# A change to a kernel

A Trainium2 kernel in raw Bass. Each change is traced through the code before it is run; then its result is given, and at the end why.

## The inputs

From the reference program:

~~~python
kernel_name = 'mk_seq_preln_d1_jaxref_r8_e2c8a8'
~~~

The reference program's inputs, by name, type and shape:

~~~text
L0_attn_x: float32 [8, 256, 128]
L0_attn_Wqkv: float32 [3072, 128]
L0_attn_bqkv: float32 [3072]
L0_attn_Wout: float32 [128, 1024]
L0_attn_bout: float32 [128]
L0_attn_rel_k_emb: float32 [129, 64]
L0_attn_rel_v_emb: float32 [129, 64]
L0_attn_alphas_raw: float32 [3, 16]
L0_ffn_base_w: float32 [128, 128]
L0_ffn_base_b: float32 [128]
L0_ffn_lora_A: float32 [128, 8]
L0_ffn_lora_B: float32 [8, 8, 128]
L0_ffn_router_w: float32 [8, 128]
L0_ffn_router_b: float32 [8]
~~~

## The kernel

This version passes the check below. Parts that the changes do not touch are left out, as marked.

~~~python
import numpy as np
import concourse.bass as bass
from concourse import mybir
from contextlib import ExitStack
def preln_attention_ffn(nc: bass.Bass, x_d, wqkv_d, bqkv_d, wout_d, bout_d, relk_d, relv_d, relvc_d, alphas_d,
                        wffn_d, bffn_d, lorab_d, out_d):
    f32, bf16 = mybir.dt.float32, mybir.dt.bfloat16
    ALU, ACT = mybir.AluOpType, mybir.ActivationFunctionType
    AX = mybir.AxisListType
    B, N, DIM = x_d.shape
    P = 128
    VOCAB, DH = relv_d.shape
    MAXREL = (VOCAB - 1) // 2
    NP = wqkv_d.shape[1] // (3 * P)
    ORDER = alphas_d.shape[1] // NP
    TOPK = 32
    ROUNDS = TOPK // 8
    SCALE = DH ** -0.5
    E_ = 8
    R_ = lorab_d.shape[0] // E_
    SCALING = 16 / R_
    EPS = 1e-5
    T = N // P
    TILES = B * T
    PAIRS = B * NP
    HEADS = 2 * PAIRS
    LOW = -3.0e38
    STEEP = 2.0 ** 64
    WIN = 192
    FILL = MAXREL - 1
    DYN = P + FILL
    ROW = 2 * DYN + P
    LEFT = MAXREL
    AROW = 2 * WIN + 2 * MAXREL
    FFN = DIM + E_ + R_
    DRING = 4
    band_d = [nc.dram_tensor(f"band_scratch{i}", (P, 2 * ROW), f32).ap() for i in range(2)]
    diag_d = [nc.dram_tensor(f"diag_scratch{i}", (P, AROW), f32).ap() for i in range(DRING)]
    ctx = ExitStack()
    with ctx:
        def sb(name, shape, dt=f32):
            return ctx.enter_context(nc.sbuf_tensor(name, shape, dt))
        def sem(name):
            return ctx.enter_context(nc.semaphore(name))
        ident = sb("ident", [P, P])
        ones = sb("ones", [P, P])
# ... lines 47 to 66 left out
        stats = sb("stats", [P, TILES, 6])
        mv = sb("mv", [P, TILES, 2])
        std = sb("std", [P, TILES])
        rstd = sb("rstd", [P, TILES])
        xn = sb("xn", [P, TILES, DIM])
        xnT = sb("xnT", [P, B * N])
# ... lines 73 to 76 left out
        skew = [sb(f"skew{i}", [P, 2, T, WIN]) for i in range(2)]
        s_sb = [sb(f"s_sb{i}", [P, T, N]) for i in range(4)]
        top8 = [sb(f"top8_{i}", [P, T, TOPK]) for i in range(2)]
        work = [sb(f"work{t}", [P, 2, N]) for t in range(T)]
        pen = [sb(f"pen{i}", [P, T, N]) for i in range(2)]
        nmax = [sb(f"nmax{i}", [P, T]) for i in range(2)]
        limit = [sb(f"limit{i}", [P, T]) for i in range(2)]
        rsum = [sb(f"rsum{i}", [P, T]) for i in range(2)]
        rinv = [sb(f"rinv{i}", [P, T]) for i in range(2)]
        a_sb = [sb(f"a_sb{i}", [P, T, N]) for i in range(3)]
        aT = [sb(f"aT{i}", [P, 2, T, N]) for i in range(4)]
        clip = [sb(f"clip{i}", [P, 2, T, MAXREL]) for i in range(2)]
        diag = [sb(f"diag{i}", [P, 2, T, P]) for i in range(2)]
        diagT = [sb(f"diagT{i}", [P, 2, T, P]) for i in range(2)]
        r1T = [sb(f"r1T{i}", [P, N]) for i in range(3)]
        r2T = [sb(f"r2T{i}", [P, N]) for i in range(2)]
        r3T = [sb(f"r3T{i}", [P, N]) for i in range(2)]
        rows = [sb(f"rows{i}", [P, 2, T, P]) for i in range(2)]
        y_sb, yn, ynT, o_sb = x_sb, xn, xnT, xn
        ffn = sb("ffn", [P, TILES, FFN])
        warm = sb("warm", [P, 1])
        shift = sb("shift", [P, TILES])
        lmax = sb("lmax", [P, TILES])
        gate = sb("gate", [P, TILES, E_])
        gsum = sb("gsum", [P, TILES])
        ginv = sb("ginv", [P, TILES])
        gbf = sb("gbf", [P, TILES, E_], bf16)
        z_sb = sb("z_sb", [P, TILES, E_, R_])
        zT = sb("zT", [P, B, P])
        def pb(name):
            return ctx.enter_context(nc.psum_tensor(name, [P, 512], f32))
        ps_qk, ps_p0, ps_p1, ps_s0, ps_s1, ps_a, ps_d, ps_y = (
            pb(n) for n in ("ps_qk", "ps_p0", "ps_p1", "ps_s0", "ps_s1", "ps_a", "ps_d", "ps_y"))
        ps_p, ps_s = [ps_p0, ps_p1], [ps_s0, ps_s1]
        ps_v, ps_r1, ps_r2, ps_r3, ps_rows = ps_qk, ps_d, ps_p1, ps_p0, ps_d
        ps_x = [ps_s0, ps_s1, ps_s0, ps_s1, ps_y]
        ps_f = [ps_s0, ps_s1, ps_s0, ps_s1, ps_s0, ps_s1, ps_s0, ps_p0]
        ps_z = [ps_qk, ps_a, ps_d]
        ps_l = [ps_s0, ps_s1, ps_qk, ps_a, ps_p0, ps_p1]
        x_in = [sem(f"x_in{g}") for g in range(TILES // 4)]
# ... lines 117 to 127 left out
        s_ready, s_saved, s_added = sem("s_ready"), sem("s_saved"), sem("s_added")
        top_step, nmax_done = sem("top_step"), sem("nmax_done")
        limit_done, ramp_done, pen_added = sem("limit_done"), sem("ramp_done"), sem("pen_added")
        exp_done, rinv_done, normed = sem("exp_done"), sem("rinv_done"), sem("normed")
        diag_out = [sem(f"diag_out{i}") for i in range(DRING)]
        diag_in = [sem(f"diag_in{i}") for i in range(DRING)]
# ... lines 134 to 137 left out
        r1_saved, r2_saved, r3_saved = sem("r1_saved"), sem("r2_saved"), sem("r3_saved")
        rows_ready, rows_saved = sem("rows_ready"), sem("rows_saved")
        proj_done, y_done, y_stats = sem("proj_done"), sem("y_done"), sem("y_stats")
        std2_done, yn_done, ynT_ready, ynT_saved = sem("std2_done"), sem("yn_done"), sem("ynT_ready"), sem("ynT_saved")
        f_ready, f_saved = sem("f_ready"), sem("f_saved")
        lmax_done, gate_exp = sem("lmax_done"), sem("gate_exp")
        z_done, zT_ready, zT_saved = sem("z_done"), sem("zT_ready"), sem("zT_saved")
# ... lines 145 to 148 left out
        def on(p):
            return 0 <= p < PAIRS
        def past(p):
            return min(p + 1, PAIRS)
        def reach(eng, semaphore, value):
            if value > 0:
                eng.wait_ge(semaphore, value)
        def ring(eng, semaphores, i):
            if i >= 0:
                eng.wait_ge(semaphores[i % len(semaphores)], 16 * (i // len(semaphores) + 1))
        SLOTS = range(-3, PAIRS + 4)
        MADE = 1 + 1 + 1 + 4 + 1 + 1 + 1
        DONE = TILES - T
        GROUPS = TILES // 4
        @block.sync
        def _(sp):
# ... lines 165 to 182 left out
            def load_wout():
                for dst, src in ((wout[:], wout_d.rearrange("(h p) n -> p h n", p=P)), (bout[:], bout_d.to_broadcast([P, DIM]))):
                    sp.dma_start(dst, src).then_inc(wout_in, 16)
                for i in range(DRING):
                    dst = bass.AP(diag_d[i].tensor, 0, [[AROW, P], [LEFT + 2 * WIN, 2], [1, LEFT]])
                    sp.dma_start(dst, zeros[:, 0:2 * LEFT].rearrange("p (h c) -> p h c", h=2)).then_inc(scratch_zero, 16)
            def load_ffn():
                for dst, src in ((wffn[:], wffn_d), (bffn[:, 0:DIM + E_], bffn_d.to_broadcast([P, DIM + E_])),
                                 (lorab[0:E_ * R_, :], lorab_d), (lorab[E_ * R_:P, :], lorab_d)):
                    sp.dma_start(dst, src).then_inc(ffn_in, 16)
            def send_a(g):
                sp.wait_ge(normed, T * (g + 1))
                if g < DRING:
                    sp.wait_ge(scratch_zero, 16 * (2 + DRING))
                ring(sp, diag_in, g - DRING)
                src = bass.AP(a_sb[g % 3][:].tensor, 0, [[T * N, P], [N + MAXREL, T], [1, WIN]])
                dst = bass.AP(diag_d[g % DRING].tensor, LEFT, [[AROW, P], [WIN, T], [1, WIN]])
                sp.dma_start(dst, src).then_inc(diag_out[g % DRING], 16)
            def fetch_diagonals(g):
                p = g // 2
                ring(sp, diag_out, g)
                reach(sp, g_ready, p - 1)
                src = bass.AP(diag_d[g % DRING].tensor, 0, [[AROW + 1, P], [LEFT + WIN + 1, T], [1, P]])
                sp.dma_start(diag[p % 2][:, g % 2, :, :], src).then_inc(diag_in[g % DRING], 16)
# ... lines 207 to 239 left out
        def _(pool):
            nc.gpsimd.memset(ones[:], 1.0).then_inc(made, 1)
            nc.gpsimd.memset(zeros[:], 0.0).then_inc(made, 1)
            pool.wait_ge(made, 2)
            nc.gpsimd.affine_select(out=ident[:], in_=ones[:], compare_op=ALU.is_equal, fill=0.0, base=0,
                                    pattern=[[-1, P]], channel_multiplier=1).then_inc(made, 1)
            for h in range(2):
                nc.gpsimd.affine_select(out=mask[:, h, 0, :], in_=ones[:, 0:MAXREL], compare_op=ALU.is_ge, fill=0.0,
                                        base=-1, pattern=[[1, MAXREL]], channel_multiplier=-1).then_inc(made, 1)
                nc.gpsimd.affine_select(out=mask[:, h, 1, :], in_=ones[:, 0:MAXREL], compare_op=ALU.is_ge, fill=0.0,
                                        base=-1 - MAXREL, pattern=[[-1, MAXREL]], channel_multiplier=1).then_inc(made, 1)
            pool.wait_ge(made, 7)
            nc.gpsimd.tensor_scalar(mask[:, :, 1, :], mask[:, :, 1, :], -1.0, 1.0, ALU.mult, ALU.mult).then_inc(made, 1)
            nc.gpsimd.memset(bffn[:, DIM + E_:FFN], 0.0).then_inc(made, 1)
            nc.gpsimd.memset(warm[:], 1.0).then_inc(made, 1)
            def add_skew(g):
                p = g // 2
                ring(pool, skew_in, g)
                pool.wait_ge(s_saved, g + 1)
                near = bass.AP(s_sb[g % 4][:].tensor, 0, [[T * N, P], [N + MAXREL, T], [1, WIN]])
                nc.gpsimd.tensor_tensor(near, near, skew[p % 2][:, g % 2, :, :], ALU.add).then_inc(s_added, 1)
            def negative_max(g):
                pool.wait_ge(top_step, 14 * g + 2)
                reach(pool, exp_done, T * (g - 1))
                nc.gpsimd.tensor_scalar(nmax[g % 2][:], top8[g % 2][:, :, 0], -1.0, 1.0, ALU.mult,
                                        ALU.mult).then_inc(nmax_done, 1)
            def scale_limit(g):
                pool.wait_ge(top_step, 14 * (g + 1))
                reach(pool, ramp_done, T * (g - 1))
                nc.gpsimd.tensor_scalar(limit[g % 2][:], top8[g % 2][:, :, TOPK - 1], STEEP, 1.0, ALU.mult,
                                        ALU.mult).then_inc(limit_done, 1)
            def fill_band(p):
                pool.wait_ge(band_saved, 2 * (p + 1))
                edges = bass.AP(band[p % 2][:].tensor, FILL, [[2 * T * DYN, P], [T * DYN, 2], [2 * P - 1, 2], [0, FILL]])
                beyond = bass.AP(band[p % 2][:].tensor, 0, [[2 * T * DYN, P], [T * DYN, 2], [FILL + 2 * P, 2], [1, FILL]])
                nc.gpsimd.tensor_scalar(beyond, edges, 1.0, 1.0, ALU.mult, ALU.mult).then_inc(band_filled, 1)
            def add_penalty(g):
                pool.wait_ge(ramp_done, T * (g + 1))
                nc.gpsimd.tensor_tensor(s_sb[g % 4][:], s_sb[g % 4][:], pen[g % 2][:], ALU.subtract).then_inc(pen_added, 1)
            def normalise(g):
                pool.wait_ge(rinv_done, g + 1)
                for t in range(T):
                    nc.gpsimd.tensor_scalar(a_sb[g % 3][:, t, :], a_sb[g % 3][:, t, :], rinv[g % 2][:, t:t + 1], 1.0,
                                            ALU.mult, ALU.mult).then_inc(normed, 1)
            def clip_block(p):
                pool.wait_ge(t_saved, 2 * p + 2)
                reach(pool, r1_ready, 2 * (p - 1))
                src = bass.AP(aT[p % 4][:].tensor, MAXREL, [[2 * T * N, P], [T * N, 2], [N + MAXREL, T], [1, MAXREL]])
                nc.gpsimd.tensor_tensor(clip[p % 2][:], src, mask[:], ALU.mult).then_inc(clipped, 1)
            def slot(q):
                if on(q - 1):
                    scale_limit(2 * q - 1)
                if on(q - 2):
                    clip_block(q - 2)
                if on(q):
                    negative_max(2 * q)
                if on(q - 1):
                    add_penalty(2 * q - 1)
                if on(q + 2):
                    fill_band(q + 2)
                if on(q):
                    add_skew(2 * q + 1)
                if on(q - 1):
                    normalise(2 * q - 1)
                if on(q):
                    scale_limit(2 * q)
                    negative_max(2 * q + 1)
                    add_penalty(2 * q)
                if on(q + 1):
                    add_skew(2 * q + 2)
                if on(q):
                    normalise(2 * q)
            def scale_wout(i):
                pool.wait_ge(alpha_done, 1)
                pool.wait_ge(wout_in, 16 * 2)
                nc.gpsimd.tensor_tensor(wk[:, i, :, :], wout[:], al[:, :, i:i + 1].to_broadcast([P, NP, DIM]),
                                        ALU.mult).then_inc(wk_done, 1)
            def add_bout(g):
                pool.wait_ge(xn_done, TILES)
                nc.gpsimd.tensor_tensor(x_sb[:, 4 * g:4 * g + 4, :], x_sb[:, 4 * g:4 * g + 4, :],
                                        bout[:].unsqueeze(1).to_broadcast([P, 4, DIM]), ALU.add).then_inc(xb_done, 1)
            def second_normal(a, e):
                for i in range(a, e):
                    nc.gpsimd.tensor_scalar(yn[:, i, :], y_sb[:, i, :], rstd[:, i:i + 1], shift[:, i:i + 1], ALU.mult,
                                            ALU.add).then_inc(yn_done, 1)
            def add_base(i, a, e):
                pool.wait_ge(f_saved, e // T)
                pool.wait_ge(y_done, e // T)
                nc.gpsimd.tensor_tensor(y_sb[:, a:e, :], y_sb[:, a:e, :], ffn[:, a:e, 0:DIM], ALU.add).then_inc(by_done, 1)
            for q in range(-3, PAIRS - 1):
                slot(q)
                if 1 <= q <= ORDER:
                    scale_wout(q - 1)
                if ORDER < q <= ORDER + GROUPS:
                    add_bout(q - ORDER - 1)
            q = PAIRS - 1
            scale_limit(2 * q - 1)
            clip_block(q - 2)
            negative_max(2 * q)
            add_penalty(2 * q - 1)
            add_skew(2 * q + 1)
            normalise(2 * q - 1)
            scale_limit(2 * q)
            negative_max(2 * q + 1)
            add_penalty(2 * q)
            pool.wait_ge(y_stats, 2)
            second_normal(0, 4)
            normalise(2 * q)
            scale_limit(2 * q + 1)
            clip_block(q - 1)
            add_penalty(2 * q + 1)
            second_normal(4, 8)
            normalise(2 * q + 1)
            second_normal(8, DONE)
            clip_block(q)
            for i, (a, e) in enumerate(((0, 4), (4, 8), (8, DONE), (DONE, TILES))):
                add_base(i, a, e)
        @block.scalar
        def _(act):
            for dst, src, semaphore in ((relk[0:DH, :], relk_d, relk_in), (relk[DH:P, :], relk_d, relk_in),
                                        (bqkv[:], bqkv_d.rearrange("p (h c) -> p h c", h=NP), cols_in)):
                act.dma_start(dst, src).then_inc(semaphore, 16)
            act.wait_ge(var_done, 1)
            nc.scalar.activation(std[:, 0:4], mv[:, 0:4, 1], ACT.Sqrt).then_inc(std_done, 1)
            def save_xnT(g):
                act.wait_ge(xnT_ready, g + 1)
                nc.scalar.copy(xnT[:, g * 4 * P:(g + 1) * 4 * P], ps_y[:]).then_inc(xnT_saved, 1)
            def save_aT(g):
                p = g // 2
                act.wait_ge(t_ready, g + 1)
                reach(act, r3_ready, 2 * (p - 3))
                nc.scalar.copy(aT[p % 4][:, g % 2, :, :].rearrange("p c n -> p (c n)"), ps_a[:]).then_inc(t_saved, 1)
            def ramp(g):
                act.wait_ge(limit_done, g + 1)
                reach(act, pen_added, g - 1)
                for t in range(T):
                    nc.scalar.activation(pen[g % 2][:, t, :], s_sb[g % 4][:, t, :], ACT.Relu, bias=limit[g % 2][:, t:t + 1],
                                         scale=-STEEP).then_inc(ramp_done, 1)
            def exponent(g):
                act.wait_ge(pen_added, g + 1)
                act.wait_ge(nmax_done, g + 1)
                reach(act, t_ready, g - 2)
                ring(act, diag_out, g - 3)
                reach(act, rinv_done, g - 1)
                for t in range(T):
                    nc.scalar.activation(a_sb[g % 3][:, t, :], s_sb[g % 4][:, t, :], ACT.Exp, bias=nmax[g % 2][:, t:t + 1],
                                         scale=1.0, accum_out=rsum[g % 2][:, t:t + 1]).then_inc(exp_done, 1)
            def save_queries(p):
# ... lines 388 to 400 left out
            def save_band(p):
                for h in range(2):
                    ring(act, band_out, 2 * p + h - 4)
                    act.wait_ge(p_ready, 2 * p + h + 1)
                    nc.scalar.copy(band[p % 2][:, h, FILL:FILL + 2 * P], ps_p[h][:, 0:2 * P]).then_inc(band_saved, 1)
            def save_scores(p):
                for h in range(2):
                    act.wait_ge(s_ready, 2 * p + h + 1)
                    reach(act, exp_done, T * (2 * p + h - 3))
                    nc.scalar.copy(s_sb[(2 * p + h) % 4][:].rearrange("p t n -> p (t n)"), ps_s[h][:]).then_inc(s_saved, 1)
            def save_diagonals(p):
                act.wait_ge(g_ready, p + 1)
                reach(act, r1_ready, 2 * (p - 1))
                nc.scalar.copy(diagT[p % 2][:].rearrange("p h t n -> p (h t n)"), ps_d[:]).then_inc(g_saved, 1)
            def save_values(p):
                act.wait_ge(v_ready, p + 1)
                reach(act, r1_ready, 2 * (p - 1))
                nc.scalar.copy(v_sb[p % 2][:].rearrange("p t d -> p (t d)"), ps_v[:, 0:N]).then_inc(v_saved, 1)
            def save_first(p):
                hp = p % NP
                act.wait_ge(r1_ready, 2 * p + 2)
                reach(act, proj_done, p - 2)
                for t in range(T):
                    nc.scalar.activation(r1T[p % 3][:, t * P:(t + 1) * P], ps_r1[:, t * P:(t + 1) * P], ACT.Identity,
                                         bias=rcol[:, hp, t:t + 1], scale=1.0).then_inc(r1_saved, 1)
            def save_second(p):
                act.wait_ge(r2_ready, 2 * p + 2)
                reach(act, proj_done, p - 1)
                nc.scalar.copy(r2T[p % 2][:], ps_r2[:, 0:N]).then_inc(r2_saved, 1)
            def save_third(p):
                act.wait_ge(r3_ready, 2 * p + 2)
                reach(act, proj_done, p - 1)
                nc.scalar.copy(r3T[p % 2][:], ps_r3[:, 0:N]).then_inc(r3_saved, 1)
            def save_rows(q):
                i = q - 2
                a, e = (0 if on(q - 2) else 1), (2 if on(q - 3) else 1)
                act.wait_ge(rows_ready, i + 1)
                reach(act, r2_ready, 2 * (i - 1))
                reach(act, r3_ready, 2 * (i - 2))
                nc.scalar.copy(rows[i % 2][:, a:e, :, :].rearrange("p r t d -> p (r t d)"),
                               ps_rows[:, a * N:e * N]).then_inc(rows_saved, 1)
            def slot(q):
# ... lines 443 to 465 left out
                if on(q - 1):
                    save_aT(2 * q - 1)
                    save_values(q - 1)
                if on(q - 2):
                    save_rows(q)
            def root(a, e):
                nc.scalar.activation(std[:, a:e], mv[:, a:e, 1], ACT.Sqrt).then_inc(std2_done, 1)
            def save_ynT(g, a, e):
                act.wait_ge(ynT_ready, g + 1)
                nc.scalar.copy(ynT[:, a * P:e * P], ps_x[g][:, 0:(e - a) * P]).then_inc(ynT_saved, 1)
            def gate_weights(i, a, e):
                act.wait_ge(lmax_done, i + 1)
                nc.scalar.activation(gate[:, a:e, :], gate[:, a:e, :], ACT.Exp).then_inc(gate_exp, 1)
            def save_zT(i, a, e):
                act.wait_ge(zT_ready, i + 1)
                nc.scalar.mul(zT[:, a:e, :].rearrange("p b n -> p (b n)"), ps_z[i][:, 0:(e - a) * P],
                              SCALING).then_inc(zT_saved, 1)
# ... lines 483 to 485 left out
            act.wait_ge(var_done, 2)
            nc.scalar.activation(std[:, 4:TILES], mv[:, 4:TILES, 1], ACT.Sqrt).then_inc(std_done, 1)
            for q in (-2, -1):
                save_band(q + 2)
                if on(q + 1):
                    save_scores(q + 1)
                save_queries(q + 3)
            act.wait_ge(late_in, 16 * 8)
            nc.scalar.activation(al[:], al[:], ACT.Exp, scale=-1.0).then_inc(alpha_exp, 1)
            act.wait_ge(relv_done, 2 * T + 1)
            for q in range(0, PAIRS):
                slot(q)
                if 0 <= q < GROUPS - 1:
                    save_xnT(q + 1)
                if q == PAIRS - 2:
                    act.wait_ge(y_stats, 1)
                    root(0, DONE)
            q = PAIRS
            ramp(2 * q - 1)
            save_aT(2 * q - 2)
            save_diagonals(q - 2)
            save_ynT(0, 0, 4)
            save_ynT(1, 4, 8)
            exponent(2 * q - 1)
            save_second(q - 3)
            save_third(q - 4)
            save_first(q - 2)
            save_ynT(2, 8, 12)
            save_ynT(3, 12, DONE)
            save_values(q - 1)
            save_aT(2 * q - 1)
            save_rows(q)
            save_second(q - 2)
            save_third(q - 3)
            save_diagonals(q - 1)
            save_first(q - 1)
            save_rows(q + 1)
            save_second(q - 1)
            save_third(q - 2)
            gate_weights(0, 0, DONE)
            save_rows(q + 2)
            nc.scalar.activation(warm[:, 0:1], warm[:, 0:1], ACT.Sqrt).then_inc(warmed, 1)
            save_third(q - 1)
            save_zT(0, 0, 4)
            save_zT(1, 4, B - 1)
            act.wait_ge(y_stats, 3)
            root(DONE, TILES)
            act.wait_ge(warmed, 1)
            nc.scalar.activation(warm[:, 0:1], warm[:, 0:1], ACT.Exp).then_inc(warmed, 1)
            save_ynT(4, DONE, TILES)
            gate_weights(1, DONE, TILES)
            save_zT(2, B - 1, B)
        @block.vector
        def _(dve):
            steps = [0]
            def own(ins):
                steps[0] += 1
                ins.then_inc(dve_p, 1)
                dve.wait_ge(dve_p, steps[0])
            def moments(a, e):
                for i in range(a, e):
                    if i % 4 == 0:
                        dve.wait_ge(x_in[i // 4], 16)
                    nc.vector.bn_stats(stats[:, i, :], x_sb[:, i, :]).then_inc(row_stats, 1)
                for i in range(a, e):
                    dve.wait_ge(row_stats, a + i + 1)
                    nc.vector.bn_aggr(mv[:, i, :], stats[:, i, :]).then_inc(row_stats, 1)
                dve.wait_ge(row_stats, 2 * e)
                nc.vector.tensor_scalar(mv[:, a:e, 1], mv[:, a:e, 1], EPS, None, ALU.add).then_inc(var_done, 1)
            def normal_rows(a, e):
                own(nc.vector.reciprocal(rstd[:, a:e], std[:, a:e]))
                for i in range(a, e):
                    nc.vector.tensor_scalar(xn[:, i, :], x_sb[:, i, :], mv[:, i, 0:1], rstd[:, i:i + 1],
                                            ALU.subtract, ALU.mult).then_inc(xn_done, 1)
            moments(0, 4)
            dve.wait_ge(std_done, 1)
            normal_rows(0, 4)
            dve.wait_ge(relk_in, 32)
            own(nc.vector.tensor_scalar(relkt[:, 0, :], relk[:, 0:P], relk[:, P:VOCAB], None, ALU.subtract))
            nc.vector.tensor_scalar(relkt[:, 1, :], relk[:, 1:VOCAB], relk[:, 0:1], None, ALU.subtract).then_inc(relk_done, 1)
            dve.wait_ge(cols_in, 16)
            nc.vector.tensor_scalar(kcol[:], bqkv[:, :, 1], SCALE, None, ALU.mult).then_inc(cols_done, 1)
            moments(4, TILES)
            dve.wait_ge(std_done, 2)
            normal_rows(4, TILES)
            dve.wait_ge(late_in, 16 * 8)
            for t in range(T):
                nc.vector.tensor_scalar(rcol[:, :, t], bqkv[:, :, 2], relvc[:, t:t + 1], None, ALU.add).then_inc(relv_done, 1)
                nc.vector.tensor_tensor(relv[:, t, :], relv[:, t, :], edge[:, t, :], ALU.subtract).then_inc(relv_done, 1)
            nc.vector.tensor_tensor(clipv[:], edge[:, 1, :], edge[:, 0, :], ALU.subtract).then_inc(relv_done, 1)
            STEPS = T * (2 * ROUNDS - 1)
            def divide(g):
                dve.wait_ge(exp_done, T * (g + 1))
                reach(dve, normed, T * (g - 1))
                nc.vector.reciprocal(rinv[g % 2][:], rsum[g % 2][:]).then_inc(rinv_done, 1)
            def top(g):
                m, s = top8[g % 2], s_sb[g % 4]
                step = STEPS * g
                dve.wait_ge(s_added, g + 1)
                reach(dve, nmax_done, g - 1)
                reach(dve, limit_done, g - 1)
                for n in range(ROUNDS):
                    for t in range(T):
                        src = s[:, t, :] if n == 0 else work[t][:, (n - 1) % 2, :]
                        if n:
                            dve.wait_ge(top_step, step - T + 1)
                        nc.vector.max(m[:, t, 8 * n:8 * n + 8], src).then_inc(top_step, 1)
                        step += 1
                    if n < ROUNDS - 1:
                        for t in range(T):
                            src = s[:, t, :] if n == 0 else work[t][:, (n - 1) % 2, :]
                            dve.wait_ge(top_step, step - T + 1)
                            nc.vector.match_replace(work[t][:, n % 2, :], m[:, t, 8 * n:8 * n + 8], src,
                                                    LOW).then_inc(top_step, 1)
                            step += 1
                    if n == 2 and g > 0:
                        divide(g - 1)
            def add_projection(b):
                i = slice(T * b, T * (b + 1))
                dve.wait_ge(xb_done, GROUPS)
                dve.wait_ge(proj_done, NP * (b + 1))
                nc.vector.tensor_tensor(y_sb[:, i, :], ps_y[:, 0:T * DIM].rearrange("p (t c) -> p t c", t=T), y_sb[:, i, :],
                                        ALU.add).then_inc(y_done, 1)
            def row_moments(b):
                n = 2 * TILES + 2 * T * b
                dve.wait_ge(y_done, b + 1)
                for t in range(T):
                    nc.vector.bn_stats(stats[:, T * b + t, :], y_sb[:, T * b + t, :]).then_inc(row_stats, 1)
                for t in range(T):
                    dve.wait_ge(row_stats, n + t + 1)
                    nc.vector.bn_aggr(mv[:, T * b + t, :], stats[:, T * b + t, :]).then_inc(row_stats, 1)
            def ready_variance(a, e):
                dve.wait_ge(row_stats, 2 * TILES + 2 * e)
                nc.vector.tensor_scalar(mv[:, a:e, 1], mv[:, a:e, 1], EPS, None, ALU.add).then_inc(y_stats, 1)
            def add_layer_bias(b):
                dve.wait_ge(f_ready, b + 1)
                nc.vector.tensor_tensor(ffn[:, T * b:T * (b + 1), :],
                                        ps_f[b][:, 0:T * FFN].rearrange("p (t c) -> p t c", t=T),
                                        bffn[:].unsqueeze(1).to_broadcast([P, T, FFN]), ALU.add).then_inc(f_saved, 1)
            def low_rank(i, a, e):
                n = e - a
                dve.wait_ge(f_saved, e // T)
                own(nc.vector.tensor_reduce(lmax[:, a:e], ffn[:, a:e, DIM:DIM + E_], AX.X, ALU.max))
                nc.vector.tensor_tensor(gate[:, a:e, :], ffn[:, a:e, DIM:DIM + E_],
                                        lmax[:, a:e].unsqueeze(2).to_broadcast([P, n, E_]), ALU.subtract).then_inc(lmax_done, 1)
                dve.wait_ge(gate_exp, i + 1)
                own(nc.vector.tensor_reduce(gsum[:, a:e], gate[:, a:e, :], AX.X, ALU.add))
                own(nc.vector.reciprocal(ginv[:, a:e], gsum[:, a:e]))
                own(nc.vector.tensor_tensor(gbf[:, a:e, :], gate[:, a:e, :],
                                            ginv[:, a:e].unsqueeze(2).to_broadcast([P, n, E_]), ALU.mult))
                nc.vector.tensor_tensor(z_sb[:, a:e, :, :], gbf[:, a:e, :].unsqueeze(3).to_broadcast([P, n, E_, R_]),
                                        ffn[:, a:e, DIM + E_:FFN].unsqueeze(2).to_broadcast([P, n, E_, R_]),
                                        ALU.mult).then_inc(z_done, 1)
            def send_rows(i, a, e):
                dve.wait_ge(by_done, (2, 3, 4)[i])
                for t in range(T):
                    dve.wait_ge(l_ready, T * i + t + 1)
                    nc.vector.tensor_tensor(o_sb[:, T * a + t:T * e:T, :],
                                            ps_l[T * i + t][:, 0:(e - a) * DIM].rearrange("p (i d) -> p i d", d=DIM),
                                            y_sb[:, T * a + t:T * e:T, :], ALU.add).then_inc(o_done, 1)
            for g in range(HEADS):
                top(g)
                if g == 0:
                    dve.wait_ge(alpha_exp, 1)
                    own(nc.vector.tensor_scalar(al[:], al[:], 1.0, None, ALU.add))
                    nc.vector.reciprocal(al[:], al[:]).then_inc(alpha_done, 1)
                q = g // 2
                if g == 2 * (PAIRS - 3):
                    ready_variance(0, DONE)
                if g == 2 * (PAIRS - 1) - 1:
                    dve.wait_ge(std2_done, 1)
                    own(nc.vector.reciprocal(rstd[:, 0:DONE], std[:, 0:DONE]))
                    nc.vector.scalar_tensor_tensor(shift[:, 0:DONE], mv[:, 0:DONE, 0], -1.0, rstd[:, 0:DONE], ALU.mult,
                                                   ALU.mult).then_inc(y_stats, 1)
                if g % 2 == 0 and q >= NP + 4 and q % NP == 4:
                    add_projection(q // NP - 1)
                    row_moments(q // NP - 1)
            divide(HEADS - 1)
            dve.wait_ge(ffn_in, 64)
            for b in range(B - 1):
                add_layer_bias(b)
            low_rank(0, 0, DONE)
            add_projection(B - 1)
            row_moments(B - 1)
            dve.wait_ge(row_stats, 4 * TILES)
            nc.vector.tensor_scalar(mv[:, DONE:TILES, 1], mv[:, DONE:TILES, 1], EPS, None, ALU.add).then_inc(y_stats, 1)
            send_rows(0, 0, 4)
            dve.wait_ge(std2_done, 2)
            own(nc.vector.reciprocal(rstd[:, DONE:TILES], std[:, DONE:TILES]))
            for i in range(DONE, TILES):
                nc.vector.tensor_scalar(yn[:, i, :], y_sb[:, i, :], mv[:, i, 0:1], rstd[:, i:i + 1],
                                        ALU.subtract, ALU.mult).then_inc(yn_done, 1)
            send_rows(1, 4, B - 1)
            add_layer_bias(B - 1)
            low_rank(1, DONE, TILES)
            send_rows(2, B - 1, B)
        @block.tensor
        def _(pe):
            mm, transpose = nc.tensor.matmul, nc.tensor.transpose
            def normal_columns(g):
                pe.wait_ge(xn_done, 4 * (g + 1))
                reach(pe, xnT_saved, g)
                for i in range(4):
                    last = transpose(ps_y[:, i * P:(i + 1) * P], xn[:, 4 * g + i, :], ident[:])
                last.then_inc(xnT_ready, 1)
            def attention_columns(g):
                pe.wait_ge(normed, T * (g + 1))
                reach(pe, t_saved, g)
                for c in range(T):
                    for t in range(T):
                        last = transpose(ps_a[:, c * N + t * P:c * N + (t + 1) * P],
                                         a_sb[g % 3][:, t, c * P:(c + 1) * P], ident[:])
                last.then_inc(t_ready, 1)
            def queries_and_keys(p):
# ... lines 700 to 711 left out
                mm(ps_k, wqkv[:, hp, P:2 * P], xnT[:, b * N:(b + 1) * N], start=True,
                   stop=True).then_inc(qk_ready, 1)
            def values(p):
                b, hp = divmod(p, NP)
                pe.wait_ge(qk_saved, 2 * past(p + 4))
                reach(pe, v_saved, p)
                for c in range(T):
                    last = mm(ps_v[:, c * P:(c + 1) * P], xnT[:, b * N + c * P:b * N + (c + 1) * P],
                              wqkv[:, hp, 2 * P:3 * P], start=True, stop=True)
                last.then_inc(v_ready, 1)
# ... lines 722 to 734 left out
            def scores(p):
                pe.wait_ge(qk_saved, 2 * p + 2)
                reach(pe, s_saved, 2 * p)
                for t in range(T):
                    for h in range(2):
                        d = slice(h * DH, (h + 1) * DH)
                        last = mm(ps_s[h][:, t * N:(t + 1) * N], q_sb[p % 3][d, t * P:(t + 1) * P], k_sb[p % 3][d, :],
                                  start=True, stop=True)
                        if t == T - 1:
                            last.then_inc(s_ready, 1)
            def diagonal_columns(p):
                for g in (2 * p, 2 * p + 1):
                    ring(pe, diag_in, g)
                reach(pe, rows_saved, p)
                for h in range(2):
                    for t in range(T):
                        last = transpose(ps_d[:, (h * T + t) * P:(h * T + t + 1) * P], diag[p % 2][:, h, t, :], ident[:])
                last.then_inc(g_ready, 1)
            def first_power(p):
                pe.wait_ge(v_saved, p + 1)
                pe.wait_ge(t_saved, 2 * p + 2)
                pe.wait_ge(g_saved, p + 1)
                pe.wait_ge(clipped, p + 1)
                for c in range(T):
                    for h in range(2):
                        d = slice(h * DH, (h + 1) * DH)
                        mm(ps_r1[d, 0:N], v_sb[p % 2][:, c, d], aT[p % 4][:, h, c, :], start=(c == 0), stop=False)
                for t in range(T):
                    for h in range(2):
                        d = slice(h * DH, (h + 1) * DH)
                        mm(ps_r1[d, t * P:(t + 1) * P], relv[:, t, :], diagT[p % 2][:, h, t, :], start=False, stop=False)
                for h in range(2):
                    d = slice(h * DH, (h + 1) * DH)
                    mm(ps_r1[d, MAXREL:MAXREL + P], clipv[:], clip[p % 2][:, h, :, :].rearrange("p t n -> p (t n)"),
                       start=False, stop=True).then_inc(r1_ready, 1)
            def next_power(ps, r, i, p, ready):
                for c in range(T):
                    for h in range(2):
                        d = slice(h * DH, (h + 1) * DH)
                        last = mm(ps[d, 0:N], r[:, i, c, d], aT[p % 4][:, h, c, :], start=(c == 0), stop=(c == T - 1))
                        if c == T - 1:
                            last.then_inc(ready, 1)
            def project(p):
                b, hp = divmod(p, NP)
                pe.wait_ge(wk_done, ORDER)
                pe.wait_ge(r1_saved, 2 * p + 2)
                pe.wait_ge(r2_saved, p + 1)
                if hp == 0:
                    reach(pe, y_done, b)
                for i, r in enumerate((r1T[p % 3], r2T[p % 2], r3T[p % 2])):
                    if i == 2:
                        pe.wait_ge(r3_saved, p + 1)
                    for t in range(T):
                        last = mm(ps_y[:, t * DIM:(t + 1) * DIM], r[:, t * P:(t + 1) * P], wk[:, i, hp, :],
                                  start=(hp == 0 and i == 0 and t == 0), stop=(hp == NP - 1 and i == ORDER - 1 and t == T - 1))
                last.then_inc(proj_done, 1)
            def second_power(p):
                pe.wait_ge(rows_saved, p + 1)
                pe.wait_ge(band_saved, 2 * past(p + 5))
                reach(pe, r2_saved, p)
                next_power(ps_r2, rows[p % 2], 0, p, r2_ready)
            def third_power(p):
                pe.wait_ge(rows_saved, p + 2)
                pe.wait_ge(band_saved, 2 * past(p + 6))
                reach(pe, r3_saved, p)
                next_power(ps_r3, rows[(p + 1) % 2], 1, p, r3_ready)
            def powers_back(q):
                pe.wait_ge(r1_saved, 2 * past(q - 2))
                reach(pe, r2_saved, q - 2)
                for i, r in ((0, r1T[(q - 2) % 3]), (1, r2T[(q - 3) % 2])):
                    if on(q - 2 - i):
                        for t in range(T):
                            last = transpose(ps_rows[:, (i * T + t) * P:(i * T + t + 1) * P], r[:, t * P:(t + 1) * P],
                                             ident[:])
                last.then_inc(rows_ready, 1)
            def slot(q):
# ... lines 811 to 831 left out
                if on(q - 2):
                    powers_back(q)
            def second_columns(g, a, e):
                pe.wait_ge(yn_done, e)
                reach(pe, ynT_saved, g - 1)
                for i in range(a, e):
                    last = transpose(ps_x[g][:, (i - a) * P:(i - a + 1) * P], yn[:, i, :], ident[:])
                last.then_inc(ynT_ready, 1)
            def layer(b):
                pe.wait_ge(ynT_saved, 4 if b < B - 1 else 5)
                reach(pe, f_saved, b - 1)
                for t in range(T):
                    i = b * T + t
                    last = mm(ps_f[b][:, t * FFN:(t + 1) * FFN], ynT[:, i * P:(i + 1) * P], wffn[:], start=True, stop=True)
                last.then_inc(f_ready, 1)
            def middle_columns(i, a, e):
                pe.wait_ge(z_done, 1 if e < B else 2)
                for b in range(a, e):
                    last = transpose(ps_z[i][:, (b - a) * P:(b - a + 1) * P],
                                     z_sb[:, T * b:T * (b + 1), :, :].rearrange("p t e r -> p (t e r)"), ident[:])
                last.then_inc(zT_ready, 1)
            def experts(i, a, e):
                pe.wait_ge(zT_saved, i + 1)
                for b in range(a, e):
                    for t in range(T):
                        z = slice(t * E_ * R_, (t + 1) * E_ * R_)
                        last = mm(ps_l[T * i + t][:, (b - a) * DIM:(b - a + 1) * DIM], zT[z, b, :], lorab[z, :],
                                  start=True, stop=True)
                        if b == e - 1:
                            last.then_inc(l_ready, 1)
            pe.wait_ge(made, MADE)
            normal_columns(0)
            queries_and_keys(0)
            for q in (-2, -1):
                relative_keys(q + 2)
                if on(q + 1):
                    scores(q + 1)
                queries_and_keys(q + 3)
            pe.wait_ge(relv_done, 2 * T + 1)
            for q in range(0, PAIRS):
                slot(q)
                if 0 <= q < GROUPS - 1:
                    normal_columns(q + 1)
            q = PAIRS
            pe.wait_ge(ffn_in, 64)
            attention_columns(2 * q - 2)
            second_columns(0, 0, 4)
            diagonal_columns(q - 2)
            second_power(q - 3)
            third_power(q - 4)
            second_columns(1, 4, 8)
            first_power(q - 2)
            values(q - 1)
            second_columns(2, 8, 12)
            project(q - 4)
            attention_columns(2 * q - 1)
            powers_back(q)
            second_columns(3, 12, DONE)
            second_power(q - 2)
            third_power(q - 3)
            layer(0)
            diagonal_columns(q - 1)
            layer(1)
            first_power(q - 1)
            layer(2)
            project(q - 3)
            powers_back(q + 1)
            layer(3)
            layer(4)
            second_power(q - 1)
            third_power(q - 2)
            layer(5)
            powers_back(q + 2)
            layer(6)
            project(q - 2)
            third_power(q - 1)
            middle_columns(0, 0, 4)
            middle_columns(1, 4, B - 1)
            project(q - 1)
            experts(0, 0, 4)
            experts(1, 4, B - 1)
            second_columns(4, DONE, TILES)
            layer(B - 1)
            middle_columns(2, B - 1, B)
            experts(2, B - 1, B)
def kernel(L0_attn_x, L0_attn_Wqkv, L0_attn_bqkv, L0_attn_Wout, L0_attn_bout, L0_attn_rel_k_emb,
           L0_attn_rel_v_emb, L0_attn_alphas_raw, L0_ffn_base_w, L0_ffn_base_b, L0_ffn_lora_A, L0_ffn_lora_B,
           L0_ffn_router_w, L0_ffn_router_b):
    import concourse.bacc as bacc
    from concourse.bass_utils import run_bass_kernel_spmd
    f = {k: np.asarray(v) for k, v in dict(
        x=L0_attn_x, wqkv=L0_attn_Wqkv, bqkv=L0_attn_bqkv, wout=L0_attn_Wout, bout=L0_attn_bout,
        relk=L0_attn_rel_k_emb, relv=L0_attn_rel_v_emb, alphas=L0_attn_alphas_raw, bw=L0_ffn_base_w,
        bb=L0_ffn_base_b, la=L0_ffn_lora_A, lb=L0_ffn_lora_B, rw=L0_ffn_router_w, rb=L0_ffn_router_b).items()}
    inner, dim = f["wqkv"].shape[0] // 3, f["wqkv"].shape[1]
    pairs = inner // 128
    w = f["wqkv"].reshape(3, pairs, 128, dim).transpose(3, 1, 0, 2).reshape(dim, -1)
    relv = f["relv"][::-1]
    ins = {
# ... lines 931 to 933 left out
        "wout": f["wout"].T,
        "bout": f["bout"][None, :],
        "relk": f["relk"][::-1].T,
        "relv": relv,
        "relvc": np.stack([relv[-1], relv[0]], axis=1),
        "alphas": f["alphas"].T.reshape(pairs, 2, -1).transpose(1, 0, 2).reshape(2, -1),
        "wffn": np.concatenate([f["bw"].T, f["rw"].T, f["la"]], axis=1),
        "bffn": np.concatenate([f["bb"], f["rb"]])[None, :],
        "lorab": f["lb"].reshape(-1, f["lb"].shape[2]),
    }
    nc = bacc.Bacc("TRN2", target_bir_lowering=False, num_devices=1)
    arrays, args = {}, []
    for name, a in ins.items():
        a = np.ascontiguousarray(a)
        arrays[f"in_{name}"] = a
        args.append(nc.dram_tensor(f"in_{name}", a.shape, mybir.dt.from_np(a.dtype), kind="ExternalInput").ap())
    args.append(nc.dram_tensor("out_0", f["x"].shape, mybir.dt.float32, kind="ExternalOutput").ap())
# ... lines 951 to 954 left out
~~~

## The check

Each version is built for the chip and then run in the instruction-level simulator with its race detector on. The run must end, and the outputs must be finite and agree with the reference within bounds. A version can fail by a data race, a semaphore race, a deadlock, NaN or inf, wrong values, a read of memory that it has not written, or a refusal by the build. The simulator fills memory that was never written with NaN and refuses most reads of bytes that still belong to an earlier tile. The race detector takes semaphore waits and drains, with what follows from them, as order. Queue order serves between TensorE's matmuls and transposes, except in the row-tile case below; on another engine it does not order a compute instruction's write after an earlier compute instruction's read, whatever the distance. It also counts as data races, when nothing orders them, two engines on one PSUM bank and 32-partition quadrant, reads included; two matmuls from different row tiles of one tiling mode into one bank and quadrant; and two Pool instructions in which different Q7 cores both read or both write the same 16 partitions, the cores being counted from each operand's start partition. A wait on an engine's compute instruction covers its earlier compute instructions. Most reads of SBUF or PSUM bytes last written under another tensor's name are refused, padding included.

## Change 1, to the kernel above

~~~diff
--- before.py
+++ after.py
@@ -25,6 +25,7 @@
     PAIRS = B * NP
     HEADS = 2 * PAIRS
     LOW = -3.0e38
+    PENALTY = 1.0e30
     STEEP = 2.0 ** 64
     WIN = 192
     FILL = MAXREL - 1
@@ -95,7 +96,6 @@
         y_sb, yn, ynT, o_sb = x_sb, xn, xnT, xn
         ffn = sb("ffn", [P, TILES, FFN])
         warm = sb("warm", [P, 1])
-        shift = sb("shift", [P, TILES])
         lmax = sb("lmax", [P, TILES])
         gate = sb("gate", [P, TILES, E_])
         gsum = sb("gsum", [P, TILES])
@@ -318,12 +318,10 @@
                 pool.wait_ge(xn_done, TILES)
                 nc.gpsimd.tensor_tensor(x_sb[:, 4 * g:4 * g + 4, :], x_sb[:, 4 * g:4 * g + 4, :],
                                         bout[:].unsqueeze(1).to_broadcast([P, 4, DIM]), ALU.add).then_inc(xb_done, 1)
-            def second_normal(a, e):
-                for i in range(a, e):
-                    nc.gpsimd.tensor_scalar(yn[:, i, :], y_sb[:, i, :], rstd[:, i:i + 1], shift[:, i:i + 1], ALU.mult,
-                                            ALU.add).then_inc(yn_done, 1)
             def add_base(i, a, e):
                 pool.wait_ge(f_saved, e // T)
+                if i == 2:
+                    pool.wait_ge(z_done, 1)
                 pool.wait_ge(y_done, e // T)
                 nc.gpsimd.tensor_tensor(y_sb[:, a:e, :], y_sb[:, a:e, :], ffn[:, a:e, 0:DIM], ALU.add).then_inc(by_done, 1)
             for q in range(-3, PAIRS - 1):
@@ -342,15 +340,8 @@
             scale_limit(2 * q)
             negative_max(2 * q + 1)
             add_penalty(2 * q)
-            pool.wait_ge(y_stats, 2)
-            second_normal(0, 4)
             normalise(2 * q)
-            scale_limit(2 * q + 1)
             clip_block(q - 1)
-            add_penalty(2 * q + 1)
-            second_normal(4, 8)
-            normalise(2 * q + 1)
-            second_normal(8, DONE)
             clip_block(q)
             for i, (a, e) in enumerate(((0, 4), (4, 8), (8, DONE), (DONE, TILES))):
                 add_base(i, a, e)
@@ -501,34 +492,33 @@
                     act.wait_ge(y_stats, 1)
                     root(0, DONE)
             q = PAIRS
-            ramp(2 * q - 1)
             save_aT(2 * q - 2)
+            exponent(2 * q - 1)
             save_diagonals(q - 2)
+            save_second(q - 3)
+            save_third(q - 4)
+            save_values(q - 1)
+            save_aT(2 * q - 1)
+            save_first(q - 2)
             save_ynT(0, 0, 4)
             save_ynT(1, 4, 8)
-            exponent(2 * q - 1)
-            save_second(q - 3)
-            save_third(q - 4)
-            save_first(q - 2)
+            save_rows(q)
+            save_diagonals(q - 1)
+            save_second(q - 2)
+            save_first(q - 1)
             save_ynT(2, 8, 12)
             save_ynT(3, 12, DONE)
-            save_values(q - 1)
-            save_aT(2 * q - 1)
-            save_rows(q)
-            save_second(q - 2)
             save_third(q - 3)
-            save_diagonals(q - 1)
-            save_first(q - 1)
             save_rows(q + 1)
             save_second(q - 1)
             save_third(q - 2)
+            save_rows(q + 2)
+            save_third(q - 1)
             gate_weights(0, 0, DONE)
-            save_rows(q + 2)
             nc.scalar.activation(warm[:, 0:1], warm[:, 0:1], ACT.Sqrt).then_inc(warmed, 1)
-            save_third(q - 1)
             save_zT(0, 0, 4)
             save_zT(1, 4, B - 1)
-            act.wait_ge(y_stats, 3)
+            act.wait_ge(y_stats, 2)
             root(DONE, TILES)
             act.wait_ge(warmed, 1)
             nc.scalar.activation(warm[:, 0:1], warm[:, 0:1], ACT.Exp).then_inc(warmed, 1)
@@ -614,6 +604,22 @@
                 for t in range(T):
                     dve.wait_ge(row_stats, n + t + 1)
                     nc.vector.bn_aggr(mv[:, T * b + t, :], stats[:, T * b + t, :]).then_inc(row_stats, 1)
+            def mask_last(g):
+                dve.wait_ge(top_step, STEPS * (g + 1))
+                dve.wait_ge(pen_added, g - 1)
+                for t in range(T):
+                    own(nc.vector.tensor_scalar(pen[g % 2][:, t, :], s_sb[g % 4][:, t, :], top8[g % 2][:, t, TOPK - 1:TOPK],
+                                                PENALTY, ALU.is_lt, ALU.mult))
+                nc.vector.tensor_tensor(s_sb[g % 4][:], s_sb[g % 4][:], pen[g % 2][:], ALU.subtract).then_inc(pen_added, 1)
+            def normalise_last(g):
+                dve.wait_ge(rinv_done, g + 1)
+                for t in range(T):
+                    nc.vector.tensor_scalar(a_sb[g % 3][:, t, :], a_sb[g % 3][:, t, :], rinv[g % 2][:, t:t + 1], None,
+                                            ALU.mult).then_inc(normed, 1)
+            def second_normal(a, e):
+                for i in range(a, e):
+                    nc.vector.tensor_scalar(yn[:, i, :], y_sb[:, i, :], mv[:, i, 0:1], rstd[:, i:i + 1],
+                                            ALU.subtract, ALU.mult).then_inc(yn_done, 1)
             def ready_variance(a, e):
                 dve.wait_ge(row_stats, 2 * TILES + 2 * e)
                 nc.vector.tensor_scalar(mv[:, a:e, 1], mv[:, a:e, 1], EPS, None, ALU.add).then_inc(y_stats, 1)
@@ -652,15 +658,16 @@
                 q = g // 2
                 if g == 2 * (PAIRS - 3):
                     ready_variance(0, DONE)
-                if g == 2 * (PAIRS - 1) - 1:
-                    dve.wait_ge(std2_done, 1)
-                    own(nc.vector.reciprocal(rstd[:, 0:DONE], std[:, 0:DONE]))
-                    nc.vector.scalar_tensor_tensor(shift[:, 0:DONE], mv[:, 0:DONE, 0], -1.0, rstd[:, 0:DONE], ALU.mult,
-                                                   ALU.mult).then_inc(y_stats, 1)
                 if g % 2 == 0 and q >= NP + 4 and q % NP == 4:
                     add_projection(q // NP - 1)
                     row_moments(q // NP - 1)
+            mask_last(HEADS - 1)
+            dve.wait_ge(std2_done, 1)
+            own(nc.vector.reciprocal(rstd[:, 0:DONE], std[:, 0:DONE]))
+            second_normal(0, 4)
             divide(HEADS - 1)
+            normalise_last(HEADS - 1)
+            second_normal(4, DONE)
             dve.wait_ge(ffn_in, 64)
             for b in range(B - 1):
                 add_layer_bias(b)
@@ -672,9 +679,7 @@
             send_rows(0, 0, 4)
             dve.wait_ge(std2_done, 2)
             own(nc.vector.reciprocal(rstd[:, DONE:TILES], std[:, DONE:TILES]))
-            for i in range(DONE, TILES):
-                nc.vector.tensor_scalar(yn[:, i, :], y_sb[:, i, :], mv[:, i, 0:1], rstd[:, i:i + 1],
-                                        ALU.subtract, ALU.mult).then_inc(yn_done, 1)
+            second_normal(DONE, TILES)
             send_rows(1, 4, B - 1)
             add_layer_bias(B - 1)
             low_rank(1, DONE, TILES)
@@ -875,39 +880,39 @@
             q = PAIRS
             pe.wait_ge(ffn_in, 64)
             attention_columns(2 * q - 2)
-            second_columns(0, 0, 4)
             diagonal_columns(q - 2)
             second_power(q - 3)
             third_power(q - 4)
+            values(q - 1)
+            attention_columns(2 * q - 1)
+            first_power(q - 2)
+            second_columns(0, 0, 4)
             second_columns(1, 4, 8)
-            first_power(q - 2)
-            values(q - 1)
+            powers_back(q)
+            project(q - 4)
+            diagonal_columns(q - 1)
+            second_power(q - 2)
+            first_power(q - 1)
             second_columns(2, 8, 12)
-            project(q - 4)
-            attention_columns(2 * q - 1)
-            powers_back(q)
             second_columns(3, 12, DONE)
-            second_power(q - 2)
             third_power(q - 3)
             layer(0)
-            diagonal_columns(q - 1)
+            powers_back(q + 1)
+            project(q - 3)
             layer(1)
-            first_power(q - 1)
+            second_power(q - 1)
+            third_power(q - 2)
             layer(2)
-            project(q - 3)
-            powers_back(q + 1)
+            powers_back(q + 2)
             layer(3)
             layer(4)
-            second_power(q - 1)
-            third_power(q - 2)
+            third_power(q - 1)
             layer(5)
-            powers_back(q + 2)
             layer(6)
             project(q - 2)
-            third_power(q - 1)
+            project(q - 1)
             middle_columns(0, 0, 4)
             middle_columns(1, 4, B - 1)
-            project(q - 1)
             experts(0, 0, 4)
             experts(1, 4, B - 1)
             second_columns(4, DONE, TILES)
~~~

### Trace

1. The hunks in order:
- `PENALTY` is added.
- The `shift` tile goes.
- Pool's `second_normal` goes, and `add_base` gains `z_done` ≥ 1 for i == 2.
- Pool's tail loses the `y_stats` wait, `scale_limit`, `add_penalty` and `normalise` of the last head, and `second_normal`.
- ACT's tail loses `ramp(2q-1)`, is reordered, and waits for `y_stats` ≥ 2 instead of 3.
- DVE gains `mask_last`, `normalise_last` and `second_normal`, and loses the `shift` block.
- DVE's tail calls the new helpers. PE's tail is reordered over ps_a, ps_d, ps_p0, ps_p1, ps_qk, ps_s0, ps_s1 and ps_y.

2. Sizes. T=2 and `ROUNDS`=4, so `STEPS`=14. The last `add_projection` in the loop must be b=B-2 for the waits to meet. Trial sizes B=8 and NP=8 give PAIRS=64, HEADS=128, TILES=16 and DONE=14. The loop then projects at q=12, 20 … 60, which is b=0..6, and the tail does b=7. The slots of ACT and PE and part of SP are left out. Their printed tails continue the same index pattern.

3. `mask_last(127)`. It waits for `top_step` ≥ 1792, which is all of `top`. `pen_added` ≥ 126 means `add_penalty(125)` has finished reading pen[1]. Each `own` orders the pen write before the subtract. s_sb[3] got its skew before `s_added` ≥ 128. Its earlier DVE reads are covered by `top_step`. No `ramp(127)` reads it now. The scalar pointer is top8[1][:, t, 31:32], fp32, with an immediate as second scalar: legal. Entries below the 32nd become about -1e30 and their Exp is 0; kept entries are unchanged, as under the ramp.

4. Two engines now increment `pen_added`. Can DVE's increment meet `exponent(126)`'s wait for 127 in place of Pool's `add_penalty(126)`? The wait for 126 in `mask_last` does not prevent it. But `top(127)` calls `divide(126)` at n == 2, with `dve.wait_ge(exp_done, T * (g + 1))` = 254. So `exponent(126)` has finished, and its wait was met by 127 Pool increments. DVE's increment is the 128th on every schedule. `exponent(127)` waits for 128. That line closes the question.

5. `normed` has the same shape: Pool gives 254 and DVE gives 2.
- Can DVE's arrive before Pool's `normalise(126)`? `divide(127)` itself waits only for `normed` ≥ 252.
- It also waits for `exp_done` ≥ 256, from `exponent(127)`. On ACT that now follows `save_aT(126)`, which waits for `t_ready` ≥ 127. `attention_columns(126)` gives that after `normed` ≥ 254.
- So Pool's increments precede DVE's, also for SP's `send_a(126)` wait of 254. `attention_columns(127)` and `send_a(127)` wait for 256.

6. Buffers of `exponent(127)`. a_sb[1] was last used by head 124: `t_ready` ≥ 125 and `ring(act, diag_out, 124)` free it. rsum[1] is freed by `rinv_done` ≥ 126. nmax[1] comes from Pool's `negative_max(127)`, which stays. `divide(127)` overwrites rinv[1] after `normalise(125)`, by `normed` ≥ 252. `normalise_last` waits for `rinv_done` ≥ 128.

7. `second_normal` on DVE reads mv, rstd and y_sb. The reciprocal is under `own`, after `std2_done` ≥ 1; `root(0, DONE)` runs at q=62. The mv rows were awaited in `ready_variance` by `row_stats` ≥ 60. y_sb was awaited by `y_done` in `row_moments`. The Trainium skill's VectorE page says a same-engine read after write needs a semaphore, and each of these has one. The subtract-then-multiply form is the plain normalisation.

8. Pool's `add_base` overwrites y_sb, and its former readers were on Pool. Does anything order it after DVE's reads? `add_base(0)` waits for `f_saved` ≥ 2, and DVE issues those after `second_normal(4, DONE)`; a wait on an engine's compute instruction covers its earlier compute instructions. `add_base(3)` waits for `f_saved` ≥ 8, after `second_normal(DONE, TILES)`. Ordered.

9. `z_done` ≥ 1 in `add_base(2)`: `low_rank(0)` needs layers 0..6 and `gate_exp`, neither of which needs `by_done`. `send_rows(0)` needs only `by_done` 2. No cycle. `y_stats` now totals 2, and both ACT waits (1, 2) match.

10. PE's order against ACT's, q=64:
- `attention_columns(126)` → `save_aT(126)`; `exponent(127)` → DVE → `attention_columns(127)`. PE's `diagonal_columns(62)`, `second_power(61)`, `third_power(60)` and `values(63)` need saves from slot 63 or earlier only, as far as printed helpers show.
- `save_values(63)` wants `r1_ready` ≥ 124, from `first_power(61)`, before the tail. `first_power(62)` wants `g_saved` 63, `clipped` 63 and `v_saved` 63. `clip_block(62)` wants `t_saved` 126.
- `powers_back(64)` wants `r1_saved` 126 and `r2_saved` 62. ACT does both before `save_rows(64)`.
- `save_second(62)` and `save_first(63)` want `proj_done` ≥ 61, and `project(60)` stands ahead of `second_power(62)`.
- `save_second(63)` wants `proj_done` ≥ 62: `project(61)` precedes `second_power(63)`.
- `save_third(63)` wants 62 too, and `third_power(63)` wants `rows_saved` 65, from `save_rows(66)`, just before it on ACT.
- `gate_weights(0)` follows; `low_rank(0)` needs `layer(6)`, which is behind `third_power(63)` but not behind `gate_exp`. No cycle.

11. Banks.
- ps_d alternates `diagonal_columns(62)`, `first_power(62)` (`g_saved` 63), `powers_back(64)` (`r1_saved` 126), `diagonal_columns(63)` (`rows_saved` 63), `first_power(63)` (`g_saved` 64), `powers_back(65)` (`r1_saved` 128), `powers_back(66)`. The last is freed by `rows_saved` ≥ 64 in `second_power(63)`.
- `second_columns(0)` takes ps_s0 with only `yn_done` ≥ 4. Is `save_scores(63)` finished? DVE passed `s_added` ≥ 128, which followed `s_saved` ≥ 128. Yes, for ps_s1 too.
- `second_columns(2)` and `second_columns(3)` wait for `ynT_saved` 1 and 2. `layer(0)` waits for 4; later layers wait for `f_saved` b-1. `experts(0)` follows `z_done`, after all of those reads.
- `layer(7)` takes ps_p0 after `r3_saved` 64 in `project(63)`. `second_columns(4)` takes ps_y after `add_projection(7)`, by `yn_done` 16.

12. Ring buffers. `save_rows(66)` overwrites rows[0] after `r2_ready` 126 and `r3_ready` 124. `save_second(63)` overwrites r2T[1] after `proj_done` 62, hence after `powers_back(64)`. `save_aT(127)` overwrites aT[3] after `r3_ready` 120. ynT shares xnT: `save_ynT(0..3)` write columns below 1792, while `values(63)` reads 1792 and up. Disjoint.

13. Weighing. The riskiest new accesses are DVE's increments of `pen_added` and `normed` beside Pool's; `divide(126)` and ACT's `save_aT(126)` ahead of `exponent(127)` close them. No fault was found in the printed lines. What remains is the left-out slot bodies and SP order. The forecast is a pass.

Verdict before the run: it passes the check (chance of passing: 87 in 100).

### Result

The version passed the check. It also gave the right result on a Trainium2 chip.

## Why change 1 passed

A near version failed with a data race:

~~~text
PsumBankConflict: PSUM bank conflict (core 0): PE WRITE(ps_y) and the earlier DVE READ(ps_y) both use PSUM bank 7, partitions 0-31, and nothing orders them: the earlier instruction is DVE instruction #2052 and engine PE is only synchronized with DVE instructions through #2051.
Prior Instruction I-12105 : DVE TensorTensor wait:S[proj_done]>=64 out=[dt.float32@x_sb_set+1792:[[2048, 128], [1, 256]]] in=[dt.float32@ps_y_set:[[512, 128], [1, 256]], dt.float32@x_sb_set+1792:[[2048, 128], [1, 256]]] op=AluOpType.add  update:S[y_done]++1
[cut]
~~~

From that version to this one:

~~~diff
--- before.py
+++ after.py
@@ -914,5 +914,4 @@
             middle_columns(0, 0, 4)
             middle_columns(1, 4, B - 1)
-            project(q - 1)
             experts(0, 0, 4)
             experts(1, 4, B - 1)
~~~

The easiest place to break is `ps_y` at the end. It holds the last batch's projection until DVE's `add_projection(B - 1)` has read it, so TensorE must not write it in between. `project(q - 1)` now stands once, straight after `project(q - 2)`. Its `last.then_inc(proj_done, 1)` brings `proj_done` to 64, which releases the read. The next TensorE write to the bank is `second_columns(4, DONE, TILES)`, since `ps_x[4]` is `ps_y`. It waits `pe.wait_ge(yn_done, e)` with e = 16, and DVE gives the last two of those counts after `add_projection(B - 1)`.

The near version kept a second `project(q - 1)` after `middle_columns(1, 4, B - 1)`. The first call already allowed the read, and the repeat has no wait for it: with `hp` = 7 the `y_done` wait is skipped, and its other waits were already met. TensorE's latest order from DVE was `z_done` from `low_rank(0, 0, DONE)`, likely the message's #2051. The next DVE instruction, #2052, is the read that waits for `proj_done` ≥ 64. The message gives the rule: two engines on one PSUM bank and partitions 0-31 need an order. The PSUM page of the Trainium skill calls such an overlap a hardware error. The near version on a chip: not run.

The trace in hindsight. Step 11 decided it: "`second_columns(4)` takes ps_y after `add_projection(7)`, by `yn_done` 16" is the line that protects the bank, though step 13 ranked the shared `pen_added` and `normed` increments as riskier. The message confirms step 2's trial sizes: `proj_done` 64, rows of 2048 and 256 columns at 1792 give DIM 128, TILES 16, B 8, NP 8.

Step 8 is false in "its former readers were on Pool": `row_moments` read `y_sb` on DVE with `bn_stats`, and tiles 14 and 15 were already normalised on DVE. Its closing waits, `f_saved` 2 and 8, recount correctly.

Steps 4, 10 and 12 partly rest on the left-out `slot` bodies; the pass settles those doubts for the simulator, and the chip run gave the right result.

To carry over. When a tail is reordered by moving a TensorE call that writes an accumulation bank, check that the call stands exactly once, and that every write after its last ready increment waits for the other engine's read of that bank.
